# A change to a kernel

A Trainium2 kernel in raw Bass. Each change is traced through the code before it is run; then its result is given, and at the end why.

## The inputs

From the reference program:

~~~python
kernel_name = 'mk_gnn_preln_d4_gnn_r8_5c6352'
~~~

The reference program's inputs, by name, type and shape:

~~~text
x: float32 [3750, 256]
src: int32 [63750]
dst: int32 [63750]
edge_attr_64: float32 [63750, 64]
edge_type_8: int32 [63750]
L0_gnn_conv_weights: float32 [8, 4, 256, 64]
L0_gnn_attn_l: float32 [8, 4, 64]
L0_gnn_attn_r: float32 [8, 4, 64]
L0_gnn_h_bias: float32 [256]
L1_gnn_W: float32 [256, 10]
L1_gnn_bias: float32 [10]
L1_gnn_cluster_emb: float32 [10, 256]
L2_gnn_eps: float32 []
L2_gnn_ee_w1: float32 [64, 256]
L2_gnn_ee_b1: float32 [256]
L2_gnn_ee_w2: float32 [256, 256]
L2_gnn_ee_b2: float32 [256]
L2_gnn_w1: float32 [256, 1024]
L2_gnn_b1: float32 [1024]
L2_gnn_g1: float32 [1024]
L2_gnn_be1: float32 [1024]
L2_gnn_w2: float32 [1024, 1024]
L2_gnn_b2: float32 [1024]
L2_gnn_g2: float32 [1024]
L2_gnn_be2: float32 [1024]
L2_gnn_w3: float32 [1024, 256]
L2_gnn_b3: float32 [256]
L2_gnn_bn_g: float32 [256]
L2_gnn_bn_b: float32 [256]
L3_gnn_gamma: float32 [256]
L3_gnn_beta: float32 [256]
L3_gnn_W_l: float32 [256, 256]
L3_gnn_b_l: float32 [256]
L3_gnn_W_r: float32 [256, 256]
~~~

## The kernel

This version passes the check below. Parts that the changes do not touch are left out, as marked.

~~~python
from contextlib import ExitStack
import concourse.bass as bass
from concourse import mybir
P = 128
F32 = mybir.dt.float32
BF16 = mybir.dt.bfloat16
I32 = mybir.dt.int32
ALU = mybir.AluOpType
ACT = mybir.ActivationFunctionType
AX = mybir.AxisListType.X
DVE = mybir.EngineType.DVE
PE = mybir.EngineType.PE
BIG = 1e30
LN_EPS = 1e-5
class Steps:
# ... lines 16 to 21 left out
    def enter(self, u, per):
        self.u, self.per, self.first = u, per, self.n
    def leave(self, trips):
        assert self.n - self.first == self.per, (self.n - self.first, self.per)
        self.n, self.u = self.first + trips * self.per, None
def gnn(nc, x, src, dst, edge_attr, edge_type, conv_w, attn_l, attn_r, h_bias, gcn_w, gcn_b, cluster,
        eps, ee_w1, ee_b1, ee_w2, ee_b2, w1, b1, g1, be1, w2, b2, g2, be2, w3, b3, bn_g, bn_b,
        gamma, beta, w_l, b_l, w_r, out):
    N, D = x.shape
# ... lines 31 to 37 left out
    NT = -(-N // P)
    NJ = NT // 2
    NTAIL = N - (NT - 1) * P
    NPAD = NT * P
# ... lines 42 to 47 left out
    AW = NPAD + 40
# ... lines 49 to 64 left out
    with ExitStack() as ctx:
# ... lines 66 to 69 left out
        PS = ctx.enter_context(nc.psum_tensor("PS", [P, 8, 512], F32))
        X = sb("X", [P, NT, D])
        SUMS = sb("SUMS", [P, 5, AW])
        SL = sb("SL", [P, 10, D])
        OHB = sb("OHB", [P, 1280])
        AL = sb("AL", [P, 2048])
        BG = sb("BG", [P, 15872])
# ... lines 77 to 81 left out
        IDENT = sb("IDENT", [P, P])
        IOTA = sb("IOTA", [P, P])
        IOTP = sb("IOTP", [P, 2])
        EPSC = sb("EPSC", [P, 1])
# ... lines 86 to 92 left out
        XST = sb("XST", [P, NT, 6])
        MV = sb("MV", [P, NT, 2])
        RS = sb("RS", [P, NT])
        NBI = sb("NBI", [P, NT])
# ... lines 97 to 99 left out
        SM = sb("SM", [P, 2, 8])
# ... lines 101 to 104 left out
        ACC, HS = SUMS[:, 0:3, :], SUMS[:, 3:5, :]
        AG = SUMS[:, 1:3, :]
# ... lines 107 to 109 left out
        HSF = HS.rearrange("p a n -> p (a n)")
        SLF = SL[:, :, :].rearrange("p a n -> p (a n)")
# ... lines 112 to 151 left out
        HTR = BG[:, 15360:15872].rearrange("p (i c n) -> p i c n", i=2, c=2)
# ... lines 153 to 155 left out
        EAT = [BG[0:ED + 1, 14336 + 512 * i:14848 + 512 * i].rearrange("p (k n) -> p k n", k=4) for i in range(2)]
        HM = [AL[:, 1024 * i:1024 * i + 1024].rearrange("p (k n) -> p k n", k=4) for i in range(2)]
        FIRST = BG[0:LT, 3584:3584 + LB * NPAD // 2].bitcast(BF16).rearrange("p (b n) -> p b n", b=LB)
        OWN, OWNR = (BG[0:LT, 11264 + LB * K * i:11264 + LB * K * (i + 1)].rearrange("p (b k) -> p b k", b=LB)
                     for i in range(2))
        OWN3 = BG[0:LT, 11344:11344 + LB * K3 // 2].bitcast(BF16).rearrange("p (b a k) -> p b a k", b=LB, a=3)
        TILE0 = BG[0:LT, 11404:11404 + NT]
        ZOWN = BG[:, 11464:11464 + NT * K].rearrange("p (t k) -> p t k", k=K)
        YS = BG[:, 12300:12300 + NT * K3 // 2].bitcast(BF16).rearrange("p (t a k) -> p t a k", a=3, k=K)
        Y = BG[:, 12800:12800 + NT * K].rearrange("p (t k) -> p t k", k=K)
        Z = BG[:, 13100:13100 + NT * K].rearrange("p (t k) -> p t k", k=K)
        ZM = BG[:, 13400:13400 + NT]
        W1S = BG[:, 0:2048].rearrange("p (c n) -> p c n", c=2)
        BR = [BG[:, 2048:3072], BG[:, 3072:4096]]
        B3R, GNR, BNR = (BG[:, 4096 + D * i:4096 + D * (i + 1)] for i in range(3))
        W2S = BG[:, 4864:13056].rearrange("p (c n) -> p c n", c=KH)
        W3S = BG[:, 13056:15104].rearrange("p (c n) -> p c n", c=KH)
        STRS = [SLF[0:K, 0:20 * P], BG[0:K, 10240:10240 + 10 * P]]
        ZR = AL[:, :].rearrange("p (i n) -> p i n", i=2)
# ... lines 175 to 197 stand in the diff
                S[name] = sem(name)
            return S[name]
        AGG_BANKS = [0, 1, 3, 7]
        a_set = [sem(f"a_set{k}") for k in range(4)]
        rows_in = [sem(f"rows_in{k}") for k in range(3)]
        PE_MARKS = {n: i + 1 for i, n in enumerate((
            "cw_ps", "base_ps", "f0_den", "n1_ps", "cb2_ps", "own_tp", "f1_tp", "w3_ps"))}
# ... lines 205 to 214 left out
        def adj(p, g, t):
            return (p * len(GROUPS) + g) * NT + t
        def adjacency_here(eng, p, g, t):
            n = adj(p, g, t)
            eng.wait_ge(s(f"a_in{n % NR}"), 16 * (n // NR + 1))
            return AR[p][n % NR]
        def mine(eng, ins, name, value):
            ins.then_inc(s(name), 1)
            eng.wait_ge(s(name), value)
        def pairs(eng, step=None, per=0):
# ... lines 225 to 238 left out
        def bc(ap, shape):
            return ap.broadcast_to(shape)
# ... lines 241 to 244 left out
        def _(sp):
            def load(dst_ap, src_ap, name):
                sp.dma_start(dst_ap, src_ap).then_inc(s(name), 16)
            def row(ap, n):
                return ap.partition_broadcast(n)
# ... lines 250 to 307 left out
            def adjacency(p, g, t):
                n, (c0, w) = adj(p, g, t), GROUPS[g]
                if n >= NR:
                    sp.wait_ge(s("a_used"), n - NR + 1)
                load(AR[p][n % NR][:, 0:w], a_d[t * P:(t + 1) * P, c0:c0 + w], f"a_in{n % NR}")
            def adjacency_from(p, first, last):
                for g in range(len(GROUPS)):
                    for t in range(NT):
                        if first <= g * NT + t < last:
                            adjacency(p, g, t)
            every = len(GROUPS) * NT
# ... lines 319 to 321 left out
            adjacency_from(0, 0, every)
            adjacency_from(1, 0, NR)
            sp.wait_ge(s("a_used"), every)
            load(W1S, w1.rearrange("(c p) n -> p c n", p=P), "mlp_in")
            for q in range(NT // 5):
                adjacency_from(1, max(NR, 5 * q - 5), 5 * q)
                sp.wait_ge(s("n2_hr"), 5 * q + 5)
                k = 5 * q % 10
                load(h2_d[5 * q * P:5 * (q + 1) * P, :].rearrange("(t p) d -> p t d", p=P),
                     SL[:, k:k + 5, :], f"h2_out{q % 2}")
            adjacency_from(1, NT - 5, every - NT)
            def w2_rows(c):
                load(W2S[:, c, :], w2[c * P:(c + 1) * P, :], "mlp_late")
# ... lines 335 to 341 stand in the diff
                        w2_rows(c)
            for c, used in ((5, 24), (6, 26), (7, 29)):
                sp.wait_ge(s("a_used"), 2 * every - NT + used)
                w2_rows(c)
            sp.wait_ge(s("a_used"), 2 * every)
            sp.wait_ge(s("mlp_in"), 16)
            load(W3S, w3.rearrange("(c p) n -> p c n", p=P), "mlp_in")
            for i in range(2):
                sp.wait_ge(s(f"h2_out{i}"), 16 * 3)
            for j in pairs(sp):
# ... lines 352 to 364 stand in the diff
                load(out[5 * q * P:(5 * q + n) * P, :].rearrange("(t p) d -> p t d", p=P), X[:, 5 * q:5 * q + n, :], "out")
            load(out[(NT - 1) * P:N, :], X[0:NTAIL, NT - 1, :], "out")
            sp.wait_ge(s("out"), 16 * (NT // 5 + 1))
            for i in range(2):
                sp.wait_ge(s(f"stage_out{i}"), 16 * NJ)
        @block.gpsimd
        def _(pool):
            step = Steps(pool, s("pool_steps"))
            step(pool.memset(IDENT[:, :], 0.0))
            pool.affine_select(out=IDENT[:, :], in_=IDENT[:, :], compare_op=ALU.not_equal, fill=1.0, base=0,
                               pattern=[[-1, P]], channel_multiplier=1).then_inc(s("const_ready"), 1)
            pool.iota(IOTA[:, :], pattern=[[1, P]], base=0, channel_multiplier=0,
# ... lines 377 to 400 left out
            for i in range(2):
                pool.wait_ge(s(f"stage_out{i}"), 16 * NJ)
            gather_feat(feat_d.rearrange("n (r d) -> (n r) d", r=R))
            pool.wait_ge(s("a_zero"), 16 * NT)
            for t in range(TR):
                if t % MOST == 0:
                    pool.wait_ge(s("dve_mark"), DVE_MARKS["adj_ready" if t else "adj_most"])
                if t >= 4:
                    pool.wait_ge(a_set[t % 4], 16 * (t // 4))
                pool.indirect_dma_start(
# ... lines 411 to 420 stand in the diff
            def rstd(l):
                act.wait_ge(s("norm_stats"), l + 1)
                act.activation(RS[:, :], MV[:, :, 1], ACT.Sqrt, bias=EPSC[:, 0:1]).then_inc(s("norm_sqrt"), 1)
                act.wait_ge(s("norm_scale"), l + 1)
            def norm_row(l, t):
                act.activation(ring(t), X[:, t, :], ACT.Relu, scale=RS[:, t:t + 1],
                               bias=NBI[:, t:t + 1]).then_inc(s(f"n{l}_hr"), 1)
            def norm_ring(l):
                rstd(l)
# ... lines 430 to 435 left out
            act.activation(B1C, B1C, ACT.Relu).then_inc(s("b1_relu"), 1)
            act.wait_ge(s("elr_done"), 2 * 4)
            for t in range(NT):
# ... lines 439 to 441 left out
                act.activation(STAGE[:, i, :, D:RW], ELS[:, t, :].rearrange("p (r h) -> p r h", r=R),
                               ACT.Copy).then_inc(s("tab_el"), 1)
                for q in range(4):
                    act.wait_ge(s("tab_ps"), 4 * t + q + 1)
                    act.activation(STAGE[:, i, 2 * q:2 * q + 2, 0:D], PS[:, 4 + q, :].rearrange("p (r n) -> p r n", r=2),
                                   ACT.Copy).then_inc(s("tab_free"), 1)
# ... lines 448 to 450 left out
            for i in range(2):
                act.wait_ge(s(f"stage_out{i}"), 16 * NJ)
            act.wait_ge(s("cont_ready"), 1)
            act.activation(ACF, bc(EPSC[:, 0:1], [P, 3 * AW]), ACT.Copy, scale=0.0).then_inc(s("acc_zero"), 1)
# ... lines 455 to 457 left out
            def soft_take(b):
                act.wait_ge(s("ex_ps"), b + 1)
                act.activation(EXT[:, b % 2, :, 1:H + 1].rearrange("p k h -> p h k"),
                               PS_EX.rearrange("p (h k) -> p h k", h=H), ACT.Copy).then_inc(s("ex_sb"), 1)
# ... lines 462 to 475 left out
            for c in range(8):
                act.wait_ge(s("deg_ps"), c + 1)
                n = min(512, AW - 512 * c)
                act.activation(DEG[:, 512 * c:512 * c + n], PS[:, 4 + c % 4, 0:n], ACT.Copy).then_inc(s("deg_sb"), 1)
            act.wait_ge(s("dve_mark"), DVE_MARKS["dg_in"])
            act.activation(DG[:, :], DG[:, :], ACT.Sqrt, bias=1.0).then_inc(s("dg_sqrt"), 1)
            norm_ring(1)
            def edge_turned(v):
# ... lines 484 to 486 left out
                act.activation(EAT[v % 2][0:ED, :, :], PS[0:ED, 2 + 4 * (v % 2), :].rearrange("p (k n) -> p k n", k=4),
                               ACT.Copy).then_inc(s("ea_t"), 1)
            def edge_relu(v, q):
# ... lines 490 to 492 left out
                act.activation(HM[v % 2][:, 2 * q:2 * q + 2, :], PS[:, 4 + q, :].rearrange("p (k n) -> p k n", k=2),
                               ACT.Relu).then_inc(s("hid_ready"), 1)
# ... lines 495 to 505 left out
            for q in range(-(-NT // 4)):
                n = min(4, NT - 4 * q)
                act.wait_ge(s("g1_tp"), q + 1)
                act.activation(STRS[q // 5][:, (q % 5) * 4 * P:((q % 5) * 4 + n) * P], PS[0:K, q % 4, 0:n * P],
                               ACT.Copy).then_inc(s("g1_st"), 1)
            def split_cast(out, in_, name, n):
                act.wait_ge(s(name), n)
                act.activation(out, in_, ACT.Copy).then_inc(s("split"), 1)
            rstd(2)
            for q in range(NT // 5):
                v = slice(5 * q, 5 * q + 5)
                for t in range(5 * q, 5 * q + 5):
                    if t >= 10:
                        act.wait_ge(s("n2_tp"), t - 9)
                        if t % 5 == 0:
                            act.wait_ge(s(f"h2_out{q % 2}"), 16 * (q // 2))
                            act.wait_ge(s("rest"), 2 * (q - 2) + 1)
                    norm_row(2, t)
                k = 5 * q % 10
                split_cast(SPLIT3[:, v, 0, :], SL[:, k:k + 5, :], "n2_hr", 5 * q + 5)
                for part in (1, 2):
                    split_cast(SPLIT3[:, v, part, :], REST, "rest", 2 * q + part)
            def hidden_norm(i, j, l):
                n = 2 * j + l + 1
                act.wait_ge(s(f"m_var{i}"), n)
                act.activation(SM[:, i, 2:3], SM[:, i, 1:2], ACT.Sqrt, bias=EPSC[:, 0:1]).then_inc(s(f"m_sqrt{i}"), 1)
                act.wait_ge(s(f"m_scale{i}"), n)
                act.activation(ZR[:, i, :], ZR[:, i, :], ACT.Identity, scale=SM[:, i, 3:4],
                               bias=SM[:, i, 4:5]).then_inc(s(f"m_z{i}"), 1)
            def out_root(i, j):
                act.wait_ge(s(f"y_var{i}"), j + 1)
                act.activation(YM[:, i, 2:3], YM[:, i, 1:2], ACT.Sqrt, bias=EPSC[:, 0:1]).then_inc(s(f"y_sqrt{i}"), 1)
            def hidden_relu(i, j, l):
                act.wait_ge(s(f"m_t{i}"), 2 * j + l + 1)
                for c in range(KH):
# ... lines 541 to 591 stand in the diff
                return pe.transpose(out_ap, in_ap, IDENT[0:k, 0:k])
            pe.sem_inc(s("agg_ps"), 20)
            pe.wait_ge(s("const_ready"), 3)
            pe.wait_ge(s("dve_mark"), DVE_MARKS["prep_ready"])
            for bank, a in enumerate((RELF, SF, STF, TF)):
                for b in range(LB):
                    last = turn(PS[:, bank, b * LT:(b + 1) * LT], a[:, b * P:(b + 1) * P], LT)
            for bank, q in ((4, 0), (5, 2)):
                for b in range(LB):
                    last = turn(PS[0:1, bank, b * LT:(b + 1) * LT], QC[:, q, b:b + 1], LT)
            for bank, e in ((6, 0), (7, P - 1)):
                for b in range(LB):
                    last = turn(PS[0:1, bank, b * LT:(b + 1) * LT], DF[:, b * P + e:b * P + e + 1], LT)
            last.then_inc(s("prep_t"), 1)
            pe.wait_ge(s("prep_used"), 1)
            def turn_ring(l, t):
# ... lines 608 to 612 left out
                turn(PS[:, bank, P:D], ring(t)[:, P:D], P).then_inc(s(f"n{l}_tp"), 1)
# ... lines 614 to 628 left out
            last.then_inc(s("pe_mark"), 1)
# ... lines 630 to 659 left out
            pe.matmul(PS[:, 3, 0:T], ONES[0:1, :], BROW, start=True, stop=True).then_inc(s("pe_mark"), 1)
            def soft_turn(b):
                pe.wait_ge(s("e_in"), b + 1)
                turn(PS_E, ET, P).then_inc(s("e_ps"), 1)
# ... lines 664 to 683 left out
            def gat_sum(b, k):
# ... lines 685 to 696 left out
                turn(PS[:, bank, 3 * P:4 * P], bc(KEY[:, n:n + 1], [P, P]), P).then_inc(s("agg_ps"), 1)
# ... lines 698 to 733 left out
            def adjacent(p, g, t, lhs):
                w = GROUPS[g][1]
                if t == 0 and g >= 2:
                    pe.wait_ge(s("d_free"), p * len(GROUPS) + g - 1)
# ... lines 738 to 749 left out
            last.then_inc(s("pe_mark"), 1)
# ... lines 751 to 772 left out
            last.then_inc(s("pe_mark"), 1)
# ... lines 774 to 778 left out
            last.then_inc(s("pe_mark"), 1)
# ... lines 780 to 796 left out
            for g, (c0, w) in enumerate(GROUPS):
                if g >= 2:
                    pe.wait_ge(s("d_free"), g - 1)
                if g == 2:
                    for b in range(LB):
                        last = turn(PS[0:LT, 7, b * K3:(b + 1) * K3], VBK[:, b * LT:(b + 1) * LT], K3)
                    last.then_inc(s("pe_mark"), 1)
# ... lines 804 to 819 left out
            pe.wait_ge(s("d_free"), len(GROUPS))
            for t in range(turned, NT):
                last = cluster_turn(t)
            last.then_inc(s("pe_mark"), 1)
# ... lines 824 to 843 left out
            for g in range(len(GROUPS)):
                if g == 1:
                    pe.wait_ge(s("n2_ht"), NT)
                for t in range(NT):
                    if g == 0 and t % 5 == 0:
                        pe.wait_ge(s("split"), 3 * (t // 5) + 3)
# ... lines 850 to 853 left out
            pe.wait_ge(s("d_free"), 2 * len(GROUPS))
# ... lines 855 to 867 left out
            def dense1(i, j):
                pe.wait_ge(s(f"m_hin{i}"), j + 1)
# ... lines 870 to 875 left out
            def dense3(i, j):
                pe.wait_ge(s(f"m_h{i}"), 2 * j + 2)
                pe.wait_ge(s("mlp_in"), 32)
                dense(i, H1T, W3S, [0], D, 4 + 2 * i).then_inc(s(f"m_y{i}"), 1)
# ... lines 880 to 886 left out
            def dense_pair(j, more):
                dense1(1, j)
                dense2(0, j, 0)
                turn_hidden(1, j, 0)
                dense2(0, j, 1)
                dense2(1, j, 0)
                turn_hidden(0, j, 1)
                if more:
                    pe.wait_ge(s("m_var0"), 2 * j + 2)
                    edge_part(0, j + 1)
                dense2(1, j, 1)
                if more:
                    dense1(0, j + 1)
                dense3(0, j)
                turn_hidden(1, j, 1)
                if more:
                    edge_part(1, j + 1)
                    turn_hidden(0, j + 1, 0)
                dense3(1, j)
            edge_part(0, 0)
            edge_part(1, 0)
            dense1(0, 0)
            turn_hidden(0, 0, 0)
            pe.wait_ge(s("mlp_late"), 16 * KH)
# ... lines 911 to 958 stand in the diff
        def _(dve):
            step = Steps(dve, s("dve_steps"))
            tt, ts, stt, cp = dve.tensor_tensor, dve.tensor_scalar, dve.scalar_tensor_tensor, dve.tensor_copy
            for t, v in ((DI, int(PAD_DST)), (SI, 0), (TI, 0)):
                dve.memset(t, v).then_inc(s("edge_pads"), 1)
            dve.memset(D80[:, NS - 1, :], int(PAD_DST)).then_inc(s("edge_pads"), 1)
            dve.memset(X[:, NT - 1, :], 0.0).then_inc(s("x_tail_zero"), 1)
            step(dve.memset(EPSC[:, :], LN_EPS))
# ... lines 967 to 969 left out
            step(cp(DF, DI))
            step(cp(SF, SI))
            step(cp(TF, TI))
            step(stt(out=STF, in0=SF, scalar=float(R), in1=TF, op0=ALU.mult, op1=ALU.add))
            step(ts(QC[:, 0, :], v3(DF)[:, :, 0], float(N), None, ALU.min))
            step(cp(QI[:, 0, :], QC[:, 0, :]))
            step(ts(QI[:, 1, :], QI[:, 0, :], 7, 7, ALU.logical_shift_right, ALU.logical_shift_left))
            step(cp(QC[:, 1, :], QI[:, 1, :]))
            step(ts(QC[:, 2, :], QC[:, 1, :], 3.0 * RH / P, None, ALU.mult))
            step(tt(v3(RELF), v3(DF), bc(QC[:, 0, :].unsqueeze(2), [LT, LB, P]), ALU.subtract))
            tt(v3(RELQ), v3(DF), bc(QC[:, 1, :].unsqueeze(2), [LT, LB, P]), ALU.subtract).then_inc(s("dve_mark"), 1)
# ... lines 981 to 983 left out
            cp(IDXST[:, :], PS[:, 2, 0:T]).then_inc(s("idx_ready"), 1)
            cp(IDXS[:, :], PS[:, 1, 0:T]).then_inc(s("idx_ready"), 1)
# ... lines 986 to 1002 left out
            def row_stats(of=X, ready=None):
                for t in range(NT):
                    if ready:
                        dve.wait_ge(s(ready), t + 1)
                    last = dve.bn_stats(XST[:, t, :], of[:, t, :])
                step(last)
                row_means()
# ... lines 1010 to 1013 left out
            def norm_scale(l):
                dve.engine_nop().then_inc(s("norm_stats"), 1)
                dve.wait_ge(s("norm_sqrt"), l + 1)
                step(dve.reciprocal(RS[:, :], RS[:, :]))
                stt(out=NBI[:, :], in0=MV[:, :, 0], scalar=-1.0, in1=RS[:, :], op0=ALU.mult, op1=ALU.mult)\
                    .then_inc(s("norm_scale"), 1)
# ... lines 1020 to 1031 left out
            cp(CSR, bc(CSUM.unsqueeze(2), [P, 2, P])).then_inc(s("dve_mark"), 1)
# ... lines 1033 to 1039 left out
            for q in range(4):
# ... lines 1041 to 1043 left out
                cp(ELS[:, 8 * q:8 * q + n, :], v[:, :, 0, :]).then_inc(s("elr_done"), 1)
# ... lines 1045 to 1047 left out
            dve.wait_ge(s("pe_mark"), PE_MARKS["cw_ps"])
            cp(CW[:, :], PS[:, 6, 0:K]).then_inc(s("tab_free"), 4)
# ... lines 1050 to 1089 left out
            ts(CONT, CONT, BIG, -BIG, ALU.mult, ALU.add).then_inc(s("cont_ready"), 1)
            dve.wait_ge(s("cont_ready"), 1)
            dve.wait_ge(s("hb_in"), 16)
            cp(BROW, BASE[:, :]).then_inc(s("dve_mark"), 1)
            step(stt(out=KEY, in0=IDXS[:, :], scalar=4096.0, in1=DREL[:, 0:T], op0=ALU.mult, op1=ALU.add))
            step(tt(X[:, :, :], X[:, :, :], bc(HB.unsqueeze(1), [P, NT, D]), ALU.add))
            dve.wait_ge(s("pe_mark"), PE_MARKS["base_ps"])
# ... lines 1097 to 1107 left out
            cp(PS_IOTA, IOTA[:, :]).then_inc(s("dve_mark"), 1)
            dve.wait_ge(s("dve_mark"), DVE_MARKS["gat_start"])
            h3 = lambda a: a.rearrange("o (h k) -> o h k", h=H)
            def soft_in(b):
# ... lines 1112 to 1114 left out
                stt(out=ET, in0=ET, scalar=0.2, in1=ET, op0=ALU.mult, op1=ALU.max).then_inc(s("e_in"), 1)
# ... lines 1116 to 1134 left out
            def soft_shift(b):
# ... lines 1136 to 1141 left out
                tt(ARG[:, 0:P], PS_E, MX, ALU.subtract).then_inc(s("e_shift"), 1)
# ... lines 1143 to 1149 left out
            dve.wait_ge(s("acc_zero"), 1)
            dve.sem_inc(s("added"), 10)
            SOFT_DVE = {0: soft_in, 3: soft_local, 6: soft_rows, 9: soft_shift}
            for b in range(NS):
# ... lines 1154 to 1156 left out
                for k in range(NB):
# ... lines 1158 to 1160 left out
                    if b > 0 and k == 0:
# ... lines 1162 to 1165 left out
                        if n == MOST:
                            cp(VAL[:, 0:MOST], MULT[:, 0:MOST]).then_inc(s("dve_mark"), 1)
# ... lines 1168 to 1179 left out
            def edge_one_hot(v):
                k = slice(4 * (v % 2), 4 * (v % 2) + 4)
                tt(OH[:, k, :], bc(IOTA[:, :].unsqueeze(1), [P, 4, P]),
                   bc(DREL[:, 4 * v:4 * v + 4].unsqueeze(2), [P, 4, P]), ALU.is_equal).then_inc(s("oh_ready"), 1)
# ... lines 1184 to 1192 left out
            def edge_adds():
                step(ts(TILE0, IOTA[0:LT, 0:NT], -float(P), None, ALU.mult))
                edge_one_hot(0)
                for v in range(NE):
# ... lines 1197 to 1202 left out
                    for k in range(4):
                        n = 4 * v + k
                        dve.wait_ge(s("agg_ps"), T + n + 21)
                        a = HS[:, :, bass.ds(base[n % 20], P)]
                        add = tt(a, a, PS[:, AGG_BANKS[k], 0:D].rearrange("p (a n) -> p a n", a=2), ALU.add)
# ... lines 1208 to 1210 left out
            def cluster_sums():
                for g, (c0, w) in enumerate(GROUPS):
                    dve.wait_ge(s("a_used"), adj(0, g, NT - 1) + 1)
                    v = PS[0:K3, 2 * (g % 2):2 * (g % 2) + 2, :].rearrange("p a n -> p (a n)")
                    if g == 0:
                        step(cp(VBK, v[:, 0:512]))
                    o = 512 if g == 0 else 0
                    cp(ACC[0:K3, 1, c0 + o - 512:c0 + w - 512], v[:, o:w]).then_inc(s("d_free"), 1)
                    if g == 1:
                        dve.wait_ge(s("pe_mark"), PE_MARKS["own_tp"])
                        step(dve.tensor_reduce(OWN, PS[0:LT, 7, 0:LB * K3].rearrange("p (b a k) -> p b k a", b=LB, a=3),
                                               AX, ALU.add))
                        for a in range(3):
                            step(cp(OWN3[:, :, a, :], OWNR if a else OWN))
# ... lines 1225 to 1231 stand in the diff
                    dve.wait_ge(s("a_used"), adj(p, g, NT - 1) + 1)
                    v = banks(g)
                    if g == 0:
# ... lines 1235 to 1243 stand in the diff
                        step(tt(a, a, held[:, :, n:n + 1], ALU.add))
            def sum_banks(g):
                return PS[:, 4 * (g % 2):4 * (g % 2) + 4, :].rearrange("p (c a) n -> p c (a n)", c=2)
            cp(VAL[:, MOST:T], MULT[:, MOST:T]).then_inc(s("dve_mark"), 1)
            dve.wait_ge(s("pe_mark"), PE_MARKS["f0_den"])
            den = PS[:, 2, 0:NT * (H + 1)].rearrange("p (t c) -> p t c", t=NT)
            cp(DG[:, :], den[:, :, 0]).then_inc(s("dve_mark"), 1)
            step(ts(RDN, den[:, :, 1:H + 1], 1e-30, None, ALU.max))
            step(dve.reciprocal(RDN, RDN))
            for t in range(NT + 1):
                if t < NT:
                    dve.wait_ge(s("f0_tp"), t + 1)
                    for h in range(H):
                        o = slice(h * DH, (h + 1) * DH)
                        last = stt(out=X[:, t, o], in0=PS[:, t % 2, o], scalar=RDN[:, t, h:h + 1], in1=X[:, t, o],
                                   op0=ALU.mult, op1=ALU.add)
# ... lines 1260 to 1268 left out
            for t in range(NT):
                take_turned(1, t)
                tt(X[:, t, :], X[:, t, :], ring(t), ALU.add).then_inc(s("n1_used"), 1)
            dve.wait_ge(s("n1_used"), NT)
            dve.wait_ge(s("pe_mark"), PE_MARKS["n1_ps"])
            step(tt(Y, PS[:, 4, 0:NT * K].rearrange("p (t k) -> p t k", k=K), bc(CW[:, :].unsqueeze(1), [P, NT, K]),
                    ALU.add))
            tt(Y, Y, bc(DG[:, :].unsqueeze(2), [P, NT, K]), ALU.mult).then_inc(s("dve_mark"), 1)
# ... lines 1277 to 1281 left out
            dve.wait_ge(s("pe_mark"), PE_MARKS["cb2_ps"])
# ... lines 1283 to 1292 left out
            dve.wait_ge(s("pe_mark"), PE_MARKS["f1_tp"])
# ... lines 1294 to 1303 left out
            tt(Z, Z, bc(ZM.unsqueeze(2), [P, NT, K]), ALU.subtract).then_inc(s("dve_mark"), 1)
# ... lines 1305 to 1307 left out
            tt(Z, Z, bc(ZM.unsqueeze(2), [P, NT, K]), ALU.mult).then_inc(s("dve_mark"), 1)
            for t in range(NT + 1):
                if t < NT:
                    dve.wait_ge(s("g1_mm"), t + 1)
                    tt(X[:, t, :], X[:, t, :], PS[:, 4 + t % 4, 0:D], ALU.add).then_inc(s("g1_done"), 1)
# ... lines 1313 to 1317 left out
            norm_scale(2)
            def split_rest(k, part, rows_in, high):
                dve.wait_ge(s("split"), 3 * k + part)
                mine(dve, tt(REST, rows_in if part == 1 else REST, high, ALU.subtract), "rest", 2 * k + part)
            for q in range(NT // 5):
                k = 5 * q % 10
                split_rest(q, 1, SL[:, k:k + 5, :], SPLIT3[:, 5 * q:5 * q + 5, 0, :])
                for t in range(5 * q, 5 * q + 5):
                    if t % 5 == 2:
                        split_rest(q, 2, None, SPLIT3[:, 5 * q:5 * q + 5, 1, :])
                    dve.wait_ge(s("n2_tp"), t + 1)
                    for c in range(2):
                        last = ts(AG[:, c, t * P:(t + 1) * P], PS[:, 4 + t % 4, c * P:(c + 1) * P], SC2, CB2[:, c:c + 1],
                                  ALU.mult, ALU.add)
                    last.then_inc(s("n2_ht"), 1)
            dve.wait_ge(s("n2_ht"), NT)
            for c in range(2):
                step(stt(out=AG[:, c, 0:NPAD], in0=DEG[:, 0:NPAD], scalar=B2C[:, c:c + 1], in1=AG[:, c, 0:NPAD],
                         op0=ALU.mult, op1=ALU.add))
# ... lines 1337 to 1343 stand in the diff
            def scalars(m, i, name, n):
                dve.wait_ge(s(name), n)
                step(dve.reciprocal(m[:, i, 3:4], m[:, i, 2:3]))
                return stt(out=m[:, i, 4:5], in0=m[:, i, 0:1], scalar=-1.0, in1=m[:, i, 3:4],
                           op0=ALU.mult, op1=ALU.mult)
            def dense_in(i, j):
                dve.wait_ge(s(f"m_ee{i}"), j + 1)
                mine(dve, tt(HIN[:, i, :, :], AG[:, :, bass.ds((2 * j + i) * P, P)],
                             PS[:, 2 * i, 0:D].rearrange("p (c n) -> p c n", c=2), ALU.add), f"m_hin{i}", j + 1)
            def hidden_stats(i, j, l):
                n = 2 * j + l + 1
                dve.wait_ge(s(f"m_ps{i}"), n)
                step(tt(ZR[:, i, :], PS[:, 2 * i:2 * i + 2, :].rearrange("p a n -> p (a n)"), BR[l], ALU.add))
                dve.nop(nofuse=True)
                dve.bn_stats(STAT[:, i, 0:6], ZR[:, i, 0:512])
                step(dve.bn_stats(STAT[:, i, 6:12], ZR[:, i, 512:1024]))
                dve.nop(nofuse=True)
                mine(dve, dve.bn_aggr(SM[:, i, 0:2], STAT[:, i, 0:12]), f"m_var{i}", n)
                mine(dve, scalars(SM, i, f"m_sqrt{i}", n), f"m_scale{i}", n)
            def dense_out(i, j):
                dve.wait_ge(s(f"m_y{i}"), j + 1)
                dve.wait_ge(s(f"h2r_in{i}"), 16 * (j + 1))
                yr = HTR[:, i, :, :].rearrange("p c n -> p (c n)")
                mine(dve, tt(yr, PS[:, 4 + 2 * i, 0:D], B3R, ALU.add), f"m_out{i}", j + 2)
                mine(dve, tt(yr, yr, H2R[:, i, :], ALU.add), f"h2r_free{i}", j + 2)
                dve.nop(nofuse=True)
                step(dve.bn_stats(STAT[:, i, 0:6], yr))
                dve.nop(nofuse=True)
                mine(dve, dve.bn_aggr(YM[:, i, 0:2], STAT[:, i, 0:6]), f"y_var{i}", j + 1)
                step(scalars(YM, i, f"y_sqrt{i}", j + 1))
                step(ts(yr, yr, YM[:, i, 3:4], YM[:, i, 4:5], ALU.mult, ALU.add))
                step(tt(yr, yr, GNR, ALU.mult))
                step(tt(yr, yr, BNR, ALU.add))
                xt = X[:, bass.ds(2 * j + i, 1), :].rearrange("p a d -> p (a d)")
                step(stt(out=xt, in0=yr, scalar=0.0, in1=xt, op0=ALU.max, op1=ALU.add))
            def mean_factor(j):
                a = SUMS[:, 0:1, bass.ds(2 * j * P, 2 * P)]
# ... lines 1381 to 1392 stand in the diff
                    dense_in(1, j + 1)
                dense_out(0, j)
                dense_out(1, j)
# ... lines 1396 to 1447 stand in the diff
                tt(X[:, t, :], X[:, t, :], PS[:, 4 + t % 4, 0:D], ALU.add).then_inc(s("o_ready"), 1)
_INS = ['x', 'src', 'dst', 'edge_attr_64', 'edge_type_8', 'L0_gnn_conv_weights', 'L0_gnn_attn_l', 'L0_gnn_attn_r',
        'L0_gnn_h_bias', 'L1_gnn_W', 'L1_gnn_bias', 'L1_gnn_cluster_emb', 'L2_gnn_eps', 'L2_gnn_ee_w1', 'L2_gnn_ee_b1',
        'L2_gnn_ee_w2', 'L2_gnn_ee_b2', 'L2_gnn_w1', 'L2_gnn_b1', 'L2_gnn_g1', 'L2_gnn_be1', 'L2_gnn_w2', 'L2_gnn_b2',
        'L2_gnn_g2', 'L2_gnn_be2', 'L2_gnn_w3', 'L2_gnn_b3', 'L2_gnn_bn_g', 'L2_gnn_bn_b', 'L3_gnn_gamma',
        'L3_gnn_beta', 'L3_gnn_W_l', 'L3_gnn_b_l', 'L3_gnn_W_r']
# ... lines 1454 to 1472 left out
~~~

## The check

Each version is built for the chip and then run in the instruction-level simulator with its race detector on. The run must end, and the outputs must be finite and agree with the reference within bounds. A version can fail by a data race, a semaphore race, a deadlock, NaN or inf, wrong values, a read of memory that it has not written, or a refusal by the build. The simulator fills memory that was never written with NaN and refuses most reads of bytes that still belong to an earlier tile.

## Change 1, to the kernel above

~~~diff
--- before.py
+++ after.py
@@ -175,23 +175,25 @@
         H1T = SLF[:, 0:2048].rearrange("p (i c n) -> p i c n", i=2, c=KH)
         HIN = OHB[:, 0:512].rearrange("p (i c n) -> p i c n", i=2, c=2)
         H2R = OHB[:, 512:1024].rearrange("p (i n) -> p i n", i=2)
-        WRAW = HSF[:, 0:1024].rearrange("p (w o n) -> p w o n", w=2, o=2)
-        WLR = HSF[:, 1024:2048].rearrange("p (w c n) -> p w c n", w=2, c=2)
-        HALL = BG[:, 0:NT * D].rearrange("p (t n) -> p t n", n=D)
+        WRAW = AG[:, 1, 0:1024].rearrange("p (w o n) -> p w o n", w=2, o=2)
+        WLR = AG[:, 1, 1024:2048].rearrange("p (w c n) -> p w c n", w=2, c=2)
+        BLR = AG[:, 1, 2048:2304]
+        GMR, BTR = BG[:, 15104:15360], OHB[:, 1024:1280]
+        HR = SLF[:, 2048:2560].rearrange("p (i n) -> p i n", i=2)
+        PART = [HS[:, 0, 0:NPAD].bitcast(BF16), HS[:, 1, 0:NPAD].bitcast(BF16), AG[:, 0, 0:NPAD].bitcast(BF16)]
+        IDENTB = IOTA[:, 0:P // 2].bitcast(BF16)
+        SG = BG[:, 0:2 * NPAD].rearrange("p (c n) -> p c n", c=2)
         VB = OHB[:, 0:1024].rearrange("p (c n) -> p c n", c=2)
         VBK = OHB[0:K3, 0:512]
         REST = OHB[:, :].rearrange("p (t n) -> p t n", t=5)
         SPLIT3 = BG[:, 2048:13568].bitcast(BF16).rearrange("p (t a n) -> p t a n", t=NT, a=3)
-        HIMID = BG[:, 7680:15360].bitcast(BF16).rearrange("p (t a n) -> p t a n", t=NT, a=2)
-        LO = HSF[:, 2816:2816 + NT * D // 2].bitcast(BF16).rearrange("p (t n) -> p t n", t=NT)
         def slots(*places):
             return [v[:, o:o + 512].bitcast(BF16) for v, o in places]
         AR = [slots(*((BG, 512 * k) for k in range(7))),
               slots(*((AL, 512 * k) for k in range(4)), *((BG, 13568 + 512 * k) for k in range(3))),
-              slots(*((SLF, 512 * k) for k in range(5)), *((AL, 512 * k) for k in range(2)))]
+              slots(*((SUMS[:, 2, :], 2304 + 512 * k) for k in range(3)), *((AL, 512 * k) for k in range(4)))]
         NR = 7
         GROUPS = [(1024 * g, min(1024, 512 + N - 1024 * g)) for g in range(-(-AD // 1024))]
-        GMR, BTR, BLR = (HSF[:, 2048 + D * i:2048 + D * (i + 1)] for i in range(3))
         S = {}
         def s(name):
             if name not in S:
@@ -335,7 +337,7 @@
             for t in range(NT):
                 adjacency(1, len(GROUPS) - 1, t)
                 if t == 8 + NR - 1:
-                    for v, a in ((BR[0], b1), (BR[1], b2), (B3R, b3), (GNR, bn_g), (BNR, bn_b)):
+                    for v, a in ((BR[0], b1), (BR[1], b2), (B3R, b3), (GNR, bn_g), (BNR, bn_b), (GMR, gamma), (BTR, beta)):
                         load(v, row(a, P), "mlp_bias")
                 for c, used in enumerate((10, 13, 16, 18, 21)):
                     if t == used + NR - 1:
@@ -352,13 +354,13 @@
                 for i in range(2):
                     sp.wait_ge(s(f"h2r_free{i}"), j + 1)
                     load(H2R[:, i, :], rows(h2_d, 2 * j + i), f"h2r_in{i}")
+            for w, a in ((0, w_l), (1, w_r)):
+                load(WRAW[:, w, :, :], a.rearrange("(o p) n -> p o n", p=P), "l3_in")
+            load(BLR, row(b_l, P), "l3_in")
+            adjacency_from(2, 0, 3)
             for i in range(2):
                 sp.wait_ge(s(f"m_y{i}"), NJ)
-            for w, a in ((0, w_l), (1, w_r)):
-                load(WRAW[:, w, :, :], a.rearrange("(o p) n -> p o n", p=P), "l3_in")
-            for t, a in ((GMR, gamma), (BTR, beta), (BLR, b_l)):
-                load(t, row(a, P), "l3_in")
-            adjacency_from(2, 0, every)
+            adjacency_from(2, 3, every)
             for q in range(NT // 5):
                 sp.wait_ge(s("o_ready"), 5 * q + 5)
                 n = 5 if q < NT // 5 - 1 else 4
@@ -411,10 +413,6 @@
                     a_d.rearrange("n (w o) -> (n w) o", o=1), bass.IndirectOffsetOnAxis(ap=IDXS[:, t:t + 1], axis=0),
                     VAL[:, t:t + 1], None,
                 ).then_inc(a_set[t % 4], 16)
-            for i in range(2):
-                pool.wait_ge(s(f"m_y{i}"), NJ)
-                pool.wait_ge(s(f"m_hin{i}"), NJ)
-            pool.memset(AG, 0.0).then_inc(s("acc_zero"), 1)
         @block.scalar
         def _(act):
             step = Steps(act, s("act_steps"))
@@ -541,51 +539,71 @@
                     last = act.activation(H1T[:, i, c, :], PS[:, 4 + 2 * i + c // 4, (c % 4) * P:(c % 4 + 1) * P],
                                           ACT.Relu, scale=COL8[:, 2 * l, c:c + 1], bias=COL8[:, 2 * l + 1, c:c + 1])
                 last.then_inc(s(f"m_h{i}"), 1)
-            def dense_pair(j, more):
+            def rows_root(p, l):
+                act.wait_ge(s("l3_d"), 7 * p + 2 * l + 1)
+                act.activation(RS[:, 2 * l:2 * l + 2], MV[:, 2 * l:2 * l + 2, 1], ACT.Sqrt,
+                               bias=EPSC[:, 0:1]).then_inc(s("l3_a"), 1)
+            def rows_first(p):
+                act.wait_ge(s("l3_d"), 7 * p + 2)
+                for i in range(2):
+                    xt = X[:, bass.ds(2 * p + i, 1), :].rearrange("p a d -> p (a d)")
+                    last = act.activation(HR[:, i, :], xt, ACT.Relu, scale=RS[:, i:i + 1], bias=NBI[:, i:i + 1])
+                last.then_inc(s("l3_a"), 1)
+            def rows_second(p):
+                act.wait_ge(s("l3_d"), 7 * p + 4)
+                for i in range(2):
+                    last = act.activation(HR[:, i, :], HR[:, i, :], ACT.Identity, scale=RS[:, 2 + i:3 + i],
+                                          bias=NBI[:, 2 + i:3 + i])
+                last.then_inc(s("l3_a"), 1)
+            def rows_part(p, a):
+                act.wait_ge(s("l3_d"), 7 * p + 5 + a)
+                act.activation(PART[a][:, bass.ds(2 * p * D, 2 * D)], HR[:, :, :].rearrange("p i n -> p (i n)"),
+                               ACT.Copy).then_inc(s("l3_a"), 1)
+            def rows_norms(p):
+                rows_root(p, 0)
+                rows_first(p)
+                rows_root(p, 1)
+                rows_second(p)
+            def dense_pair(j, more, behind):
                 hidden_norm(1, j, 0)
                 hidden_relu(1, j, 0)
+                if behind:
+                    rows_norms(j - 1)
                 hidden_norm(0, j, 1)
+                if behind:
+                    rows_part(j - 1, 0)
+                    rows_part(j - 1, 1)
                 hidden_relu(0, j, 1)
+                if behind:
+                    rows_part(j - 1, 2)
                 hidden_norm(1, j, 1)
-                hidden_relu(1, j, 1)
                 if more:
                     hidden_norm(0, j + 1, 0)
+                hidden_relu(1, j, 1)
                 out_root(0, j)
                 if more:
                     hidden_relu(0, j + 1, 0)
                 out_root(1, j)
             hidden_norm(0, 0, 0)
             hidden_relu(0, 0, 0)
-            with act.Fori(0, NJ - 1) as j:
-                dense_pair(j, True)
-            dense_pair(NJ - 1, False)
-            rstd(3)
-            for i in range(2):
-                act.wait_ge(s(f"m_y{i}"), NJ)
-            for t in range(NT):
-                act.activation(HALL[:, t, :], X[:, t, :], ACT.Relu, scale=RS[:, t:t + 1],
-                               bias=NBI[:, t:t + 1]).then_inc(s("n3_in"), 1)
-            rstd(4)
-            for t in range(NT):
-                act.activation(HALL[:, t, :], HALL[:, t, :], ACT.Identity, scale=RS[:, t:t + 1],
-                               bias=NBI[:, t:t + 1]).then_inc(s("n3_z"), 1)
+            dense_pair(0, True, False)
+            with act.Fori(0, NJ - 2) as w:
+                dense_pair(w + 1, True, True)
+            dense_pair(NJ - 1, False, True)
+            act.wait_ge(s("pe_mark"), PE_MARKS["w3_ps"])
+            for w in range(2):
+                act.activation(WLR[:, w, :, :].rearrange("p c n -> p (c n)"), PS[:, 6 + w, :], ACT.Copy).then_inc(s("w3_sb"), 1)
+            rows_norms(NJ - 1)
+            for a in range(3):
+                rows_part(NJ - 1, a)
             def self_columns(t):
                 act.wait_ge(s("n3_tp"), t + 1)
                 if t >= 2:
                     act.wait_ge(s("n3_ps"), t - 1)
-                act.activation(HTR[:, t % 2, :, :].rearrange("p c n -> p (c n)"), PS[:, 4 + t % 2, 0:D],
+                act.activation(HTR[:, t % 2, :, :].rearrange("p c n -> p (c n)"), PS[:, t % 2, 0:D],
                                ACT.Copy).then_inc(s("n3_ht"), 1)
-            def split_rows(q, part):
-                v = slice(5 * q, 5 * q + 5)
-                n = NT // 5
-                split_cast(HIMID[:, v, part, :] if part < 2 else LO[:, v, :], REST if part else HALL[:, v, :],
-                           "rest" if part else "h3_rows", 2 * (n + q) + part if part else q + 1)
-            for part in range(3):
-                split_rows(0, part)
             for t in range(NT):
                 self_columns(t)
-                if t // 5 + 1 < NT // 5 and t % 5 < 3:
-                    split_rows(t // 5 + 1, t % 5)
         @block.tensor
         def _(pe):
             def turn(out_ap, in_ap, k):
@@ -911,48 +929,58 @@
             with pe.Fori(0, NJ - 1) as j:
                 dense_pair(j, True)
             dense_pair(NJ - 1, False)
-            pe.wait_ge(s("l3_in"), 16 * 5)
+            pe.wait_ge(s("l3_in"), 16 * 3)
             for w in range(2):
+                pe.wait_ge(s("m_out1"), NJ + 1)
                 for c in range(2):
                     for o in range(2):
-                        last = turn(PS[:, 2 + w, (2 * c + o) * P:(2 * c + o + 1) * P], WRAW[:, w, o, c * P:(c + 1) * P], P)
+                        last = turn(PS[:, 6 + w, (2 * c + o) * P:(2 * c + o + 1) * P], WRAW[:, w, o, c * P:(c + 1) * P], P)
             last.then_inc(s("pe_mark"), 1)
-            pe.wait_ge(s("w3_sb"), 2)
             def self_turn(t):
-                pe.wait_ge(s("h3_rows"), t // 5 + 1)
                 if t >= 2:
                     pe.wait_ge(s("n3_ht"), t - 1)
                 for c in range(2):
-                    last = turn(PS[:, 4 + t % 2, c * P:(c + 1) * P], HALL[:, t, c * P:(c + 1) * P], P)
+                    for a in range(3):
+                        last = pe.matmul(PS[:, t % 2, c * P:(c + 1) * P], PART[a][:, t * D + c * P:t * D + (c + 1) * P],
+                                         IDENTB, start=(a == 0), stop=(a == 2))
                 last.then_inc(s("n3_tp"), 1)
             def self_product(t):
                 pe.wait_ge(s("n3_ht"), t + 1)
                 if t >= 2:
                     pe.wait_ge(s("n3_done"), t - 1)
                 for c in range(2):
-                    last = pe.matmul(PS[:, 6 + t % 2, 0:D], HTR[:, t % 2, c, :], WLR[:, 1, c, :],
+                    last = pe.matmul(PS[:, 2 + t % 2, 0:D], HTR[:, t % 2, c, :], WLR[:, 1, c, :],
                                      start=(c == 0), stop=(c == 1))
                 last.then_inc(s("n3_ps"), 1)
             def h3_part(t, part):
-                return HIMID[:, t, part, :] if part < 2 else LO[:, t, :]
+                return PART[part][:, t * D:(t + 1) * D]
             for g in range(len(GROUPS)):
                 if g == 1:
+                    pe.wait_ge(s("w3_sb"), 2)
+                if g == 2:
                     pe.wait_ge(s("n3_done"), NT)
                 for t in range(NT):
-                    if g == 0:
-                        self_turn(t)
-                        if t % 5 == 0:
-                            pe.wait_ge(s("split"), 3 * (NT // 5 + t // 5) + 3)
+                    if g == 0 and t % 2 == 0:
+                        pe.wait_ge(s("l3_a"), 7 * (t // 2) + 7)
                     adjacent(2, g, t, h3_part)
-                    if g == 0:
-                        self_product(t)
+                    if g == 1:
+                        if t == 1:
+                            pe.wait_ge(s("d_free"), 2 * len(GROUPS) + 1)
+                            self_turn(0)
+                        if t >= 2:
+                            self_turn(t - 1)
+                            self_product(t - 2)
+                if g == 1:
+                    self_turn(NT - 1)
+                    self_product(NT - 2)
+                    self_product(NT - 1)
             pe.wait_ge(s("d_free"), 3 * len(GROUPS) - 1)
             for t in range(NT):
                 pe.wait_ge(s("o_mean"), t // 5 + 1)
                 if t >= 4:
                     pe.wait_ge(s("o_ready"), t - 3)
                 for c in range(2):
-                    last = pe.matmul(PS[:, 4 + t % 4, 0:D], AG[:, c, t * P:(t + 1) * P], WLR[:, 0, c, :],
+                    last = pe.matmul(PS[:, 4 + t % 4, 0:D], SG[:, c, t * P:(t + 1) * P], WLR[:, 0, c, :],
                                      start=(c == 0), stop=(c == 1))
                 last.then_inc(s("o_ps"), 1)
         @block.vector
@@ -1225,7 +1253,7 @@
                             if a < 2:
                                 step(tt(OWNR, OWNR if a else OWN, OWN3[:, :, a, :], ALU.subtract))
                         dve.engine_nop().then_inc(s("dve_mark"), 1)
-            def neighbours(p, into, held, banks, ahead=None):
+            def neighbours(p, into, held, banks, fresh=False, ahead=None, beside=None):
                 for g, (c0, w) in enumerate(GROUPS):
                     if ahead and g == len(GROUPS) - 1:
                         ahead()
@@ -1235,9 +1263,11 @@
                         step(cp(held, v[:, :, 0:512]))
                     o = 512 if g == 0 else 0
                     a = into[:, :, c0 + o - 512:c0 + w - 512]
-                    step(tt(a, a, v[:, :, o:w], ALU.add))
+                    step(cp(a, v[:, :, o:w]) if fresh else tt(a, a, v[:, :, o:w], ALU.add))
                     dve.engine_nop().then_inc(s("d_free"), 1)
                     for n in range(GR * g, min(GR * (g + 1), TR)):
+                        if beside and g == 0 and n % 5 == 0 and n // 5 < NT:
+                            beside(n // 5)
                         if n % 10 == 0:
                             base = bases(n, 10)
                         a = into[:, :, bass.ds(base[n % 10], 1)]
@@ -1337,7 +1367,8 @@
             step(dve.memset(AG[:, :, NPAD:AW], 0.0))
             dve.wait_ge(s("split"), 3 * NT // 5)
             neighbours(1, AG, VB, sum_banks)
-            dve.wait_ge(s("mlp_bias"), 16 * 5)
+            cp(IDENTB, IDENT[:, :])
+            dve.wait_ge(s("mlp_bias"), 16 * 7)
             for i in range(2):
                 dve.sem_inc(s(f"m_out{i}"), 1)
                 dve.sem_inc(s(f"h2r_free{i}"), 1)
@@ -1381,12 +1412,52 @@
                 step(ts(a, a, 1.0, None, ALU.max))
                 dve.nop(nofuse=True)
                 step(dve.reciprocal(a, a))
-            def dense_pair(j, more):
+            def rows_stats(p, l):
+                if l:
+                    dve.wait_ge(s("l3_a"), 7 * p + 2)
+                for i in range(2):
+                    of = HR[:, i, :] if l else X[:, bass.ds(2 * p + i, 1), :].rearrange("p a d -> p (a d)")
+                    dve.nop(nofuse=True)
+                    last = dve.bn_stats(XST[:, 2 * l + i, :], of)
+                step(last)
+                dve.nop(nofuse=True)
+                for i in range(2):
+                    last = dve.bn_aggr(MV[:, 2 * l + i, :], XST[:, 2 * l + i, :])
+                last.then_inc(s("l3_d"), 1)
+            def rows_scale(p, l):
+                v = slice(2 * l, 2 * l + 2)
+                dve.wait_ge(s("l3_a"), 7 * p + 2 * l + 1)
+                dve.nop(nofuse=True)
+                step(dve.reciprocal(RS[:, v], RS[:, v]))
+                stt(out=NBI[:, v], in0=MV[:, v, 0], scalar=-1.0, in1=RS[:, v], op0=ALU.mult, op1=ALU.mult)\
+                    .then_inc(s("l3_d"), 1)
+            def rows_affine(p):
+                dve.wait_ge(s("l3_a"), 7 * p + 4)
+                step(tt(HR, HR, bc(GMR.unsqueeze(1), [P, 2, D]), ALU.mult))
+                step(tt(HR, HR, bc(BTR.unsqueeze(1), [P, 2, D]), ALU.add))
+                ts(HR, HR, 0.0, None, ALU.max).then_inc(s("l3_d"), 1)
+            def rows_rest(p, a):
+                dve.wait_ge(s("l3_a"), 7 * p + 5 + a)
+                h = HR[:, :, :].rearrange("p i n -> p (i n)")
+                tt(h, h, PART[a][:, bass.ds(2 * p * D, 2 * D)], ALU.subtract).then_inc(s("l3_d"), 1)
+            def rows_norms(p):
+                rows_stats(p, 0)
+                rows_scale(p, 0)
+                rows_stats(p, 1)
+                rows_scale(p, 1)
+            def dense_pair(j, more, behind):
                 hidden_stats(1, j, 0)
                 mean_factor(j)
+                if behind:
+                    rows_norms(j - 1)
                 hidden_stats(0, j, 1)
+                if behind:
+                    rows_affine(j - 1)
+                    rows_rest(j - 1, 0)
                 if more:
                     dense_in(0, j + 1)
+                if behind:
+                    rows_rest(j - 1, 1)
                 hidden_stats(1, j, 1)
                 if more:
                     hidden_stats(0, j + 1, 0)
@@ -1396,52 +1467,29 @@
             for i in range(2):
                 dense_in(i, 0)
             hidden_stats(0, 0, 0)
-            with dve.Fori(0, NJ - 1) as j:
-                step.enter(j, 4 * 3 + 2 * 7 + 2)
-                dense_pair(j, True)
-                step.leave(NJ - 1)
-            dense_pair(NJ - 1, False)
-            row_stats()
-            norm_scale(3)
-            dve.wait_ge(s("pe_mark"), PE_MARKS["w3_ps"])
-            for w in range(2):
-                cp(WLR[:, w, :, :].rearrange("p c n -> p (c n)"), PS[:, 2 + w, :]).then_inc(s("w3_sb"), 1)
-            row_stats(HALL, "n3_in")
-            norm_scale(4)
-            def h3_rows(q):
-                dve.wait_ge(s("n3_z"), 5 * q + 5)
-                v = HALL[:, 5 * q:5 * q + 5, :]
-                step(tt(v, v, bc(GMR.unsqueeze(1), [P, 5, D]), ALU.mult))
-                step(tt(v, v, bc(BTR.unsqueeze(1), [P, 5, D]), ALU.add))
-                mine(dve, ts(v, v, 0.0, None, ALU.max), "h3_rows", q + 1)
+            dense_pair(0, True, False)
+            with dve.Fori(0, NJ - 2) as w:
+                step.enter(w, 4 * 3 + 2 * 7 + 2 + 6)
+                dense_pair(w + 1, True, True)
+                step.leave(NJ - 2)
+            dense_pair(NJ - 1, False, True)
+            rows_norms(NJ - 1)
+            rows_affine(NJ - 1)
+            for a in range(2):
+                rows_rest(NJ - 1, a)
+            dve.wait_ge(s("l3_in"), 16 * 3)
+            step(tt(X[:, :, :], X[:, :, :], bc(BLR.unsqueeze(1), [P, NT, D]), ALU.add))
             def self_add(t):
                 dve.wait_ge(s("n3_ps"), t + 1)
-                mine(dve, tt(X[:, t, :], X[:, t, :], PS[:, 6 + t % 2, 0:D], ALU.add), "n3_done", t + 1)
-                step(tt(X[:, t, :], X[:, t, :], BLR, ALU.add))
-            def split_h3(q, part):
-                v = slice(5 * q, 5 * q + 5)
-                split_rest(NT // 5 + q, part, HALL[:, v, :], HIMID[:, v, part - 1, :])
-            h3_rows(0)
-            h3_rows(1)
-            split_h3(0, 1)
-            split_h3(0, 2)
-            for q in range(NT // 5):
-                for k in range(5):
-                    self_add(5 * q + k)
-                    if k == 0 and q + 2 < NT // 5:
-                        h3_rows(q + 2)
-                    if k in (1, 2) and q + 1 < NT // 5:
-                        split_h3(q + 1, k)
-            dve.wait_ge(s("acc_zero"), 2)
-            dve.wait_ge(s("split"), 6 * NT // 5)
+                tt(X[:, t, :], X[:, t, :], PS[:, 2 + t % 2, 0:D], ALU.add).then_inc(s("n3_done"), 1)
             def mean_of(q):
-                v = ACC[:, :, 5 * q * P:5 * (q + 1) * P]
-                tt(v[:, 1:3], v[:, 1:3], bc(v[:, 0:1], [P, 2, 5 * P]), ALU.mult).then_inc(s("o_mean"), 1)
+                v = slice(5 * q * P, 5 * (q + 1) * P)
+                tt(SG[:, :, v], SG[:, :, v], bc(SUMS[:, 0:1, v], [P, 2, 5 * P]), ALU.mult).then_inc(s("o_mean"), 1)
             def first_means():
                 for q in range(NT // 5 - 1):
                     mean_of(q)
             assert GROUPS[-1][0] - 512 >= (NT // 5 - 1) * 5 * P and 3 * GR >= TR
-            neighbours(2, AG, VB, sum_banks, ahead=first_means)
+            neighbours(2, SG, VB, sum_banks, fresh=True, ahead=first_means, beside=self_add)
             mean_of(NT // 5 - 1)
             for t in range(NT):
                 dve.wait_ge(s("o_ps"), t + 1)
~~~

### Trace

1. The hunks in order:
   - Views: WRAW, WLR, BLR move to row 2 of SUMS (`AG[:, 1, ...]`). GMR is BG 15104:15360, BTR is OHB 1024:1280, HR is SLF 2048:2560. PART covers HS rows 0 and 1 and AG row 0 as bf16. IDENTB overlays IOTA, SG is BG 0:2*NPAD. `AR[2]` gets new slots.
   - SP: `mlp_bias` has seven loads; `l3_in` has three, issued before the `m_y` waits; `adjacency_from(2, 0, 3)` also precedes those waits.
   - Pool: the memset of AG goes.
   - ACT: layer-3 rows run one pair behind, on `l3_a`/`l3_d`; WLR is copied from banks 6 and 7.
   - PE: turns by bf16 matmul in banks 0/1, products in banks 2/3, during g == 1.
   - DVE: `fresh` and `beside` in `neighbours`, the IDENTB copy, row statistics inside the loop.

2. Sizes. SPLIT3 holds 11520 words, or 23040 bf16, equal to NT*3*256, so NT = 30. The waits `16 * 3` on two `h2_out` semaphores agree (NT//5 = 6). NPAD = 3840, NJ = 15. The assert `GROUPS[-1][0] - 512 >= 3200` excludes 4 groups, and a sixth group would have negative width. So len(GROUPS) = 5 and every = 150.

3. BTR and GMR loads. Do they overwrite live data? BTR lies in REST. The loads are issued at t = 14 of the last p = 1 group, after an `a_used` wait. PE passed every `split` wait in group 0, so ACT's last read of REST is done. GMR begins at 15104, where the last `AR[1]` slot (14592:15104) and W3S end. Both close on what is printed.

4. WRAW, BLR and slots in SUMS row 2. `dense_in` reads AG up to column 3839. Does SP load too early? For j = 14, SP waits `h2r_free{i}` >= 15. `sem_inc` gives 1 and `dense_out(i, j)` brings j + 2, so 15 means dense_out(i, 13) has reached its second operation. `dense_in(1, 14)` precedes `dense_out(0, 13)` in the DVE program, and `dense_in` waits on its own `m_hin`. The AG reads are finished, so this closes for row 2.

5. Early adjacency loads. `adjacency_from(2, 0, 3)` calls `adjacency(2, 0, t)` for t = 0, 1, 2. Which slots are these? The slot is `AR[p][n % NR]` with `n = (p * len(GROUPS) + g) * NT + t`. For t = 0, n = 10*30 = 300, and 300 = 7*42 + 6, so slot 6. For t = 1, n = 301 is slot 0; t = 2 is slot 1. A middle tile, n = 303, is slot 2; n = 304 is slot 3.

6. Slot bytes. `AR[2]` is three SUMS slots (indices 0..2, columns 2304, 2816, 3328), then AL at 512*k for k = 0..3 (indices 3..6). Slot 6 is therefore AL[:, 1536:2048]. `ZR = AL[:, :].rearrange("p (i n) -> p i n", i=2)` makes ZR[:, 1, :] AL 1024:2048. The first early load thus writes the region of ZR[:, 1, 512:1024].

7. Is anything ordering that DMA after the last use of ZR? The only wait in `adjacency` is `a_used` >= 300 - 7 + 1 = 294, concerning p = 1 tiles, met before the MLP: SP already waited for `a_used` >= 300. The `l3_in` loads are not waited for. The last useful SP wait is `h2r_free1` >= 15, reached within dense_out(1, 13). The `m_y{i}` >= NJ waits come after the three loads.

8. Users of ZR after that point. In pair 14, DVE `hidden_stats(1, 14, 0)` writes ZR[:, 1, :] by `tt(ZR[:, i, :], PS..., BR[l], ALU.add)` and reads it in `bn_stats(..., ZR[:, i, 512:1024])`. ACT `hidden_norm(1, 14, 0)` reads and rewrites it. PE turns it. `hidden_stats(1, 14, 1)` repeats all this. None waits on `a_in6` or on SP, and SP waits on none of them. The DMA write of w columns into AL 1536:2048 is unordered with them, on every schedule.

9. Could pair 14 still be covered by program order? The DMA page of the Trainium skill states that the ordering an author has is a completion semaphore waited for before issuing. No such wait stands between ZR's last PE read and this load. The suspicion stands.

10. PART writes. PART[2] for pair p covers AG row 0 words 256p..256p+255, the columns of pair p. `dense_in` has moved on to p + 2 at most, and pair p was read earlier. For HS, the ACT copy follows `l3_d`, which follows DVE's `m_ee` waits for that pair. The lines of `edge_part` are left out; the chain printed is enough if it reads only its own pair's columns.

11. Counts. `l3_a` per pair: root, first, root, second, three parts = 7. `l3_d`: stats, scale, stats, scale, affine, two rests = 7. Waits 7p+1, 7p+2, 7p+3, 7p+4, 7p+5+a agree with the program order. Added steps: 2 in stats, 2 in scale, 2 in affine = 6, matching `+ 6`.

12. PSUM. The W turns use banks 6 and 7 after `m_out1` >= NJ + 1 = 16, reached by dense_out(1, 14). Group 1 waits for `w3_sb` 2 before using banks 4..7. Turns in banks 0/1 wait `d_free` 11, after DVE read group 0. Group 2 waits for `n3_done` 30. `beside` supplies self_add(0..29) if the g = 0 loop reaches n = 145; GR is left out. These close as printed.

13. IDENTB. The DVE copy precedes later DVE increments that reach PE through `l3_a`, and DVE is a FIFO engine. The matmul PART.T @ identity, summed over three parts, gives the transpose, with start at a == 0 for each c.

14. Ranking: the bookkeeping elsewhere closes. The load of tile n = 300 into AL 1536:2048 is unordered against DVE, ACT and PE use of ZR[:, 1, :] in pair 14, whatever the timing. The race detector is expected to report it before any value comparison.

Verdict before the run: it fails with a data race (chance of passing: 6 in 100).

### Result

The version failed with a data race.

~~~text
RaceCondition: Single-core race (core 0)
WRITE(AL) without proper synchronization with prior op WRITE(AL) that updates a_in6 to 688, but this WRITE only waited on a_in6 >= 672. The prior op is SDMA packets on HWDGE queue of SP (qSPDynamicHW) engines 0,1,2,3,4,5,6,7,8,9,10,11,12,13,14,15 (#655 on engine 0).
Prior Instruction I-1154 :  SP DMACopy wait:S[a_used]>=294 out=[dt.bfloat16@AL_set+3072:[[4096, 128], [1, 1024]]] in=[dt.bfloat16@a_d_set:[[4352, 128], [1, 1024]]] queue=qSPDynamicHW mode=Copy oob_is_err=True cce_op=AluOpType.bypass single_packet=False ant_dge_precooked=True  update:S[a_in6]+=16
Current Instruction I-48113 : DVE TensorTensor wait:S[m_ps1]>=29 out=[dt.float32@AL_set+1024:[[2048, 128], [1, 1024]]] in=[dt.float32@PS_set+1024:[[4096, 128], [1, 1024]], dt.float32@BG_set+2048:[[15872, 128], [1, 1024]]] op=AluOpType.add  update:S[dve_steps]++1
~~~

## Trying a fix

Steps 5 to 8 found this fault. I-1154 is tile 300, slot 6: `a_in6` goes to 688 = 16 * 43, and bf16 offset 3072 is AL word 1536. I-48113 is `hidden_stats(1, 14, 0)`, with `m_ps1` >= 29. Tiles 300 to 302 need slots 6, 0 and 1 outside ZR.

~~~diff
--- before.py
+++ after.py
@@ -192,5 +192,6 @@
         AR = [slots(*((BG, 512 * k) for k in range(7))),
               slots(*((AL, 512 * k) for k in range(4)), *((BG, 13568 + 512 * k) for k in range(3))),
-              slots(*((SUMS[:, 2, :], 2304 + 512 * k) for k in range(3)), *((AL, 512 * k) for k in range(4)))]
+              slots(*((SUMS[:, 2, :], 2304 + 512 * k) for k in range(2)), *((AL, 512 * k) for k in range(4)),
+                    (SUMS[:, 2, :], 3328))]
         NR = 7
         GROUPS = [(1024 * g, min(1024, 512 + N - 1024 * g)) for g in range(-(-AD // 1024))]
~~~

The three early tiles now land in row 2 of SUMS at 3328, 2304 and 2816, whose last readers in `dense_in` precede `h2r_free1` >= 15. All four AL slots belong to tiles 303 to 306, issued after both `m_y` waits. The slot count stays seven and the bytes are the same. The remaining risk is a second fault in the large change, hidden by this early stop, chiefly in left-out lines. Chance of passing: 85 in 100.

The patched version gave wrong values.

~~~text
output 0 (3750, 256): relative error 2.610e-02 (under 2e-2 is asked for); farthest at (3158, 60): 0.4274404048919678 for -0.688959538936615
~~~

### A second try, on top of the first

The first race is gone; wrong values it hid now show. In `neighbours`, `held` columns are added at `base[n]` after each group's sums. With `3 * GR >= TR` all these adds happen while g <= 2, when only columns below 2560 are taken: 512 + 2 * 1024. Group 3 takes 2560:3584, which holds row 3158, and `fresh=True` makes it a `cp`, overwriting what was added there. Groups 1, 2 and 4 can lose adds alike. That `base` reaches later groups' columns rests on left-out lines, so it is likely. The change traded a zeroed sum for this copy. The sums can accumulate onto zero in any order. Delaying the adds would break `first_means`, which scales before the last group. So SG is zeroed once after the pairs, and the call drops `fresh`.

~~~diff
--- before.py
+++ after.py
@@ -1491,5 +1491,6 @@
                     mean_of(q)
             assert GROUPS[-1][0] - 512 >= (NT // 5 - 1) * 5 * P and 3 * GR >= TR
-            neighbours(2, SG, VB, sum_banks, fresh=True, ahead=first_means, beside=self_add)
+            step(dve.memset(SG, 0.0))
+            neighbours(2, SG, VB, sum_banks, ahead=first_means, beside=self_add)
             mean_of(NT // 5 - 1)
             for t in range(NT):
~~~

Both kinds of sum now add onto zero, so their order no longer matters. The memset follows `dense_out(1, 14)`, whose `m_y1` wait comes after PE's last reads of W1S and W2S; BR and the rows from 4096 are read by DVE itself. `step` orders it before the adds, outside the counted loop. SG's padding columns become zero too. The remaining risk is another value fault within the same error figure. Chance of passing: 88 in 100.

The patched version passed the check.

The patched version passed, though it was not run on a chip. The pass bears out both causes; which columns `base` reaches rested on left-out lines. The patch cures both faults and gives up the `fresh` copy for a memset; that parameter's branch is now unused. "Delaying the adds would break `first_means`" is too wide: adds made after group 3 but before `ahead()` would not break it. The memset was not tested without the slot change.

## Why change 1 failed

Two rules decide the case. The first comes from the message and the code: where a DMA and a compute access meet on the same bytes and one of them writes, the access must be ordered after the DMA's completion, or the DMA after the access, directly or through a chain of waits or an explicit drain. Before change 1 every tile of pass 2 followed the `m_y{i}` >= NJ waits, so no load could meet a live ZR.

The second comes from the code: a copy may start a sum only where it precedes every add to the same bytes. In `neighbours` the printed lines make only group 0's copy sure to do so. Before change 1, Pool zeroed AG, DVE waited for `acc_zero` >= 2, and every group was added.

A chip can be harmed by the race and would lose the adds. If the load lands first, ZR overwrites the adjacency tile; if it lands between write and read, the second half of `ZR[:, 1, :]` is lost. The Trainium skill's architecture page calls unsynchronised access to the same memory a real hazard. The lost adds depend on no timing, since they follow DVE's own program order.

The trace in hindsight. The verdict held, and steps 5 to 8 decided it: the slot, the AL range, the early wait and the user in pair 14 were all named there.

Step 10 rests on the left-out `edge_part`, step 12 on the left-out `GR`, and step 8's PE read on the left-out `turn_hidden`.

Step 14's claim that the bookkeeping elsewhere closes was false for the change as a whole. The trace listed `fresh` in step 1 and never compared its copies with the `held` adds. The race stopped the first run, so the lost adds showed only in the next run, as wrong values. The patched version then passed with SG zeroed and every group added.

To carry over. When a prefetch is moved ahead of a wait, compute the ring slot of each moved tile from its running index and compare the bytes with every buffer still live there. The first tile of a pass need not take slot 0. When a copy replaces an add onto zero, check that no other add to those bytes comes before it.
